# A change to a kernel

A Trainium2 kernel in raw Bass. Each change is traced through the code before it is run; then its result is given, and at the end why.

## The inputs

From the reference program:

~~~python
kernel_name = 'mk_seq_preln_d2_jaxref_r8_6cfa47'
~~~

The reference program's inputs, by name, type and shape:

~~~text
L0_attn_x: float32 [2, 1024, 256]
L0_attn_w_qkv: float32 [768, 256]
L0_attn_w_proj: float32 [256, 256]
L0_attn_b_proj: float32 [256]
L0_ffn_Wg: float32 [2, 256]
L0_ffn_W0a: float32 [512, 256]
L0_ffn_b0a: float32 [512]
L0_ffn_W0b: float32 [256, 512]
L0_ffn_b0b: float32 [256]
L0_ffn_W1a: float32 [512, 256]
L0_ffn_b1a: float32 [512]
L0_ffn_W1b: float32 [256, 512]
L0_ffn_b1b: float32 [256]
L1_attn_Wq: float32 [256, 2048]
L1_attn_bq: float32 [2048]
L1_attn_Wk: float32 [256, 2048]
L1_attn_bk: float32 [2048]
L1_attn_Wv: float32 [256, 2048]
L1_attn_bv: float32 [2048]
L1_attn_Wo: float32 [2048, 256]
L1_attn_bo: float32 [256]
L1_ffn_w1: float32 [1024, 256]
L1_ffn_b1: float32 [1024]
L1_ffn_w2: float32 [256, 1024]
L1_ffn_b2: float32 [256]
~~~

## The kernel

This version passes the check below. Parts that the changes do not touch are left out, as marked.

~~~python
from contextlib import ExitStack
import concourse.bass as bass
from concourse import mybir
from concourse.alu_op_type import AluOpType as ALU
ACT = mybir.ActivationFunctionType
AX = mybir.AxisListType
F32 = mybir.dt.float32
F32R = mybir.dt.float32r
P = 128
B, T, C = 2, 1024, 256
TB = T // P
NT = B * TB
CH = C // P
G = 512
NG = B * T // G
TPG = G // P
EPS_LN = 1e-5
H0, D0 = 8, 32
HPH = P // D0
VW = D0 + 1
NW = P + HPH
EPS_A = 1e-15
H1, D1 = 16, 128
SCALE = float(D1) ** -0.5
QH = 4
QUADS = H1 // QH
KB = B + B * CH
XW = C + 2
F0, F1 = 512, 1024
FT = 4
UNITS = 2 * NG
def hidden(k, g, e):
    return [("H", k, g, e, f) for f in range(FT)]
def outputs(k, g, e):
    return [("Y", k, g, e, q) for q in range(2)]
def weave(main, *extra):
    plan = []
    for n, item in enumerate(main):
        plan.append(item)
        plan += extra[n] if n < len(extra) else []
    return plan
def make_plan():
    plan = [("S", 0, 0), ("W", "qkv"), ("N", 0, 0), ("T", 0, 0), ("S", 0, 1), ("kv", 0), ("N", 0, 1), ("kv", 1), ("vk", 0),
            ("T", 0, 1), ("kv", 2), ("vk", 1), ("kv", 3), ("vk", 2), ("q", 0), ("S", 0, 2), ("kv", 4), ("vk", 3), ("q", 1),
            ("kv", 5), ("vk", 4), ("N", 0, 2), ("q", 2), ("kv", 6), ("vk", 5), ("q", 3), ("S", 0, 3), ("kv", 7), ("vk", 6),
            ("T", 0, 2), ("vk", 7), ("kv", 8), ("bd", 0), ("N", 0, 3), ("W", "proj")]
    plan += weave([("kv", 9), ("vk", 8), ("kv", 10), ("vk", 9), ("kv", 11), ("vk", 10), ("kv", 12), ("vk", 11), ("kv", 13),
                   ("vk", 12), ("kv", 14), ("vk", 13), ("kv", 15), ("vk", 14)],
                  [("nd", 0), ("T", 0, 3)], [("W", "wg"), ("nd", 1)], [("nd", 2)], [("W", "w0a"), ("nd", 3)],
                  [("OT", 0), ("nd", 4)], [("W", "w0b"), ("nd", 5)], [("nd", 6), ("pr", 0)], [("W", "w1a"), ("nd", 7)],
                  [("pr", 1), ("OT", 1)], [("W", "w1b"), ("S", 1, 0)], [("pr", 2)], [("N", 1, 0)], [("pr", 3), ("S", 1, 1)],
                  [("T", 1, 0)])
    plan += [("q", 4), ("vk", 15), ("q", 5), ("bd", 1), ("N", 1, 1), ("gate", 0), ("q", 6), ("mk", 0)]
    plan += weave(hidden(1, 0, 0), [("q", 7)], [("T", 1, 1)], [("nd", 8)], [("nd", 9)])
    plan += weave(hidden(1, 0, 1), [("nd", 10)], [("nd", 11)], [("OT", 2), ("nd", 12)], [("nd", 13)])
    plan += weave(outputs(1, 0, 0), [("pr", 4), ("nd", 14)], [("pr", 5), ("nd", 15), ("gate", 1)])
    plan += weave(hidden(1, 1, 0), [("OT", 3), ("S", 1, 2)], [("pr", 6)], [("N", 1, 2)], [("pr", 7), ("mk", 1)])
    plan += weave(outputs(1, 0, 1), [("S", 1, 3)], [("wo", 0)])
    plan += weave(hidden(1, 1, 1), [("T", 1, 2)], [], [("wo", 1)], [("wo", 2), ("gate", 2)])
    plan += weave(outputs(1, 1, 0), [("N", 1, 3)], [("wo", 3)])
    plan += weave(hidden(1, 2, 0), [], [], [], [("mk", 2), ("wo", 4)])
    plan += weave(outputs(1, 1, 1), [("S", 2, 0)])
    plan += weave(hidden(1, 2, 1), [("T", 1, 3)], [("N", 2, 0)], [("wo", 5)], [("gate", 3)])
    plan += weave(outputs(1, 2, 0), [("R", 2, 0)], [("S", 2, 1)])
    plan += weave(hidden(1, 3, 0), [("wo", 6)], [("N", 2, 1)], [], [("mk", 3)])
    plan += weave(outputs(1, 2, 1), [("wo", 7)], [("R", 2, 1)])
    plan += weave(hidden(1, 3, 1), [("S", 2, 2)], [], [], [("N", 2, 2), ("ws",)])
    plan += weave(outputs(1, 3, 0), [("R", 2, 2)], [("gr", 0)])
    plan += weave(outputs(1, 3, 1), [], [("S", 2, 3), ("gr", 1), ("N", 2, 3), ("qw", "k", 0), ("ev", 0)])
    plan += [("gr", 2), ("R", 2, 3), ("qw", "v", 0), ("gr", 3), ("qw", "q", 0), ("kb", 0, 0), ("ev", 1), ("kb", 0, 1)]
    plan += weave([("kb", 0, i) for i in range(2, KB)], [], [("z", 0, 0)], [("z", 0, 1)])
    plan.append(("qw", "k", 1))
    between = {0: [[("fa", i)] for i in range(4)], 1: [[("ft", i)] for i in range(4)],
               2: [[("ft", 4)], [("ft", 5), ("S", 3, 0)], [("ft", 6)], [("ft", 7), ("N", 3, 0)]]}
    for Q in range(QUADS):
        plan += [("s", Q, 0)] + [("T", 3, 0)] * (Q == QUADS - 1) + [("s", Q, 1)]
        if Q == 1:
            plan.append(("fs",))
        if Q < QUADS - 1:
            bt = between[Q]
            plan += [("kb", Q + 1, 0)] + [("z", Q, 0)] * (Q > 0) + [("kb", Q + 1, 1), ("p", Q, 0)]
            plan += [("z", Q, 1)] * (Q > 0) + [("p", Q, 1), ("t", Q, 0), ("kb", Q + 1, 2), ("z", Q, 2), ("t", Q, 1)]
            plan += [("qw", "q", Q + 1)] + bt[0] + [("z", Q, 3), ("kb", Q + 1, 3), ("o", Q, 0)] + bt[1]
            plan += [("qw", "v", Q + 1), ("kb", Q + 1, 4)] + bt[2] + [("kb", Q + 1, 5)]
            plan += ([("qw", "k", Q + 2)] if Q + 2 < QUADS else []) + [("o", Q, 1)] + bt[3]
    h = hidden(3, 0, 0)
    plan += [("z", 3, 0), h[0], ("p", 3, 0), ("z", 3, 1), h[1], ("p", 3, 1), ("t", 3, 0), ("z", 3, 2), h[2],
             ("t", 3, 1), ("z", 3, 3), h[3], ("o", 3, 0), ("S", 3, 2)]
    plan += weave(hidden(3, 0, 1), [("o", 3, 1), ("N", 3, 2)], [], [("T", 3, 2)])
    plan += outputs(3, 0, 0)
    plan += weave(hidden(3, 2, 0), [("S", 3, 1)], [], [("N", 3, 1)])
    plan += outputs(3, 0, 1)
    plan += weave(hidden(3, 2, 1), [("T", 3, 1)], [("S", 3, 3)])
    plan += weave(outputs(3, 2, 0), [("N", 3, 3)])
# ... lines 95 to 98 left out
PLAN = make_plan()
assert len(set(PLAN)) == len(PLAN)
assert [i[1:] for i in PLAN if i[0] == "S"] == [i[1:] for i in PLAN if i[0] == "N"]
AT = {item: n for n, item in enumerate(PLAN)}
def earlier(kind, item, **fixed):
    return sum(1 for n in PLAN[:AT[item]] if n[0] == kind and all(n[int(k[1:])] == v for k, v in fixed.items()))
def turn(item):
    return earlier("T", item) + earlier("OT", item)
def transformer(nc, x_in, wqkv, wproj, bproj, wg, w0a, b0a, w0b, b0b, w1a, b1a, w1b, b1b,
                wq, wk, wv, wo, bk, bqc, bvc, bo, f1, fb1, f2, fb2, ident_in, out):
    with ExitStack() as ctx:
        def place(name, shape, dt, at):
            where = (at[0] + 31) // 32 * 32
            size = 4
            for n in shape[1:]:
                size *= n
            at[0] = where + size
            return nc.alloc_sbuf_tensor_at(name, shape, dt, offset=where)
        def sem(name):
            return ctx.enter_context(nc.semaphore(name))
# ... lines 119 to 139 left out
        sx = place("sx", [P, CH, B], F32, top)
# ... lines 141 to 148 left out
        xn = place("xn", [P, 2 * TPG, C], F32, [end])
# ... lines 150 to 160 left out
        def ffn_buffers(tag, at):
            hf, hh, hl = place(f"hf{tag}", [P, 2, G], F32, at), [], []
            for e in range(2):
                hh.append(place(f"hh{tag}{e}", [P, FT, G], F32R, at))
                hl.append(place(f"hl{tag}{e}", [P, FT, G], F32R, at))
            return hf, hh, hl
# ... lines 167 to 178 left out
        BD = place("BD", [P, CH, NW], F32, lin)
        BDh = place("BDh", [P, CH, NW], F32R, lin)
        BDl = place("BDl", [P, CH, NW], F32R, lin)
        on = place("on", [P, 2 * TPG, C], F32, lin)
# ... lines 183 to 191 left out
        Rh = place("Rh", [P, CH, 2, B, C], F32R, up)
        Rl = place("Rl", [P, CH, 2, B, C], F32R, up)
# ... lines 194 to 197 left out
        S = place("S", [P, QH, B, D1], F32, ovr)
# ... lines 199 to 229 left out
        FF = {1: ff0, 3: ff1}
        ps = ctx.enter_context(nc.psum_tensor("ps", [P, 8, 512], F32))
# ... lines 232 to 234 left out
        w0_hi = {k: sem(f"{k}_hi") for k in (*wshape, "wg")}
        w0_lo = {k: sem(f"{k}_lo") for k in (*wshape, "wg")}
        ones_set = sem("ones_set")
        dve_chain = sem("dve_chain")
        var_ready, rstd_ready, xn_ready = sem("var_ready"), sem("rstd_ready"), sem("xn_ready")
# ... lines 240 to 243 left out
        nd_filled, o_norm = sem("nd_filled"), sem("o_norm")
# ... lines 245 to 259 left out
        gr_filled, gr_hi, gr_lo = sem("gram_filled"), sem("gram_hi"), sem("gram_lo")
        sx_ready, sx_hi, sx_lo = sem("sx_ready"), sem("sx_hi"), sem("sx_lo")
# ... lines 262 to 270 left out
        def wait(eng, s, v):
            if v > 0:
                eng.wait_ge(s, v)
        def f32(ap):
            return ap.bitcast(F32)
        def x_final(k, g):
            if k == 0:
                return x_in_s[g], 16
            if k == 1:
                return x1_added, 2 * (g + 1)
            if k == 2:
                return y_added[1], 2 * (unit_of(1, g, 1) + 1)
            return o_added, QUADS * (1 + g % 2)
        def unit_of(k, g, e):
            return earlier("H", ("H", k, g, e, 0), _1=k) // FT
        def ring_free(k, g):
            n = earlier("N", ("N", k, g)) - 2
            if n < 0:
                return xn_ready, 0
            k2, g2 = [i[1:] for i in PLAN if i[0] == "N"][n]
            if k2 == 2:
                return xr_lo, g2 + 1
            return xT_filled, CH * (turn(("T", k2, g2)) + 1)
        def buffers_free(eng, k, u):
            if k == 1 and u == 0:
                for w in wshape:
                    eng.wait_ge(w0_lo[w], 1)
            if k == 3 and u == 0:
                for w in "kqv":
                    eng.wait_ge(w_lo[w], QUADS)
                eng.wait_ge(b_filled, KB * QUADS)
            if k == 3 and u == 1:
                eng.wait_ge(s_filled, 2 * QUADS)
                eng.wait_ge(z_filled, QH * QUADS)
        def bias_turn(k, g):
            return sum(1 for n in PLAN[:AT[("N", k, g)] + 1] if n[0] == "N" and n[1] != 1)
        def slot(k, g):
            return earlier("N", ("N", k, g)) % 2
        def span(g):
            return slice(g % 2 * G, (g % 2 + 1) * G)
        def gram_bank(b):
            return 4 if b == 0 else 0
        def key_bank(Q, i):
            return (6 if Q == 0 else 0) + i % 2
        block = ctx.enter_context(nc.Block())
        @block.sync
        def _(sp):
            xv = x_in.rearrange("b (p t) c -> p b t c", p=P)
            def load_x(g):
                sp.dma_start(x[:, g * TPG:(g + 1) * TPG, :],
                             xv[:, g // 2, g % 2 * TPG:(g % 2 + 1) * TPG, :]).then_inc(x_in_s[g], 16)
# ... lines 322 to 327 left out
            load_x(3)
            sp.dma_start(raw0["proj"][:], wproj.rearrange("(c p) n -> p c n", p=P)).then_inc(w0_in["proj"], 16)
            sp.dma_start(wgs[:], wg.rearrange("(c p) n -> p c n", p=P)).then_inc(cst_in, 16)
            for dst, src in ((b0as[:], b0a), (b1as[:], b1a), (fb1s[:], fb1), (bqcs[:], bqc), (bvcs[:], bvc),
                             (rows0[:, 1, :], b0b.partition_broadcast(P)), (rows0[:, 2, :], b1b.partition_broadcast(P)),
                             (rows1[:, 0, :], bo.partition_broadcast(P)), (rows1[:, 1, :], fb2.partition_broadcast(P))):
                sp.dma_start(dst, src).then_inc(cst_in, 16)
            for k, src in (("w0a", w0a), ("w0b", w0b), ("w1a", w1a), ("w1b", w1b)):
                sp.dma_start(raw0[k][:], src.rearrange("(c p) n -> p c n", p=P)).then_inc(w0_in[k], 16)
            wov = wo.rearrange("(s p t) n -> p t s n", s=2, p=P)
            for s in range(2):
                sp.dma_start(woraw[:, :, s * C:(s + 1) * C], wov[:, :, s, :]).then_inc(wo_in, 16)
            def load_quad(k, Q):
                w = {"q": wq, "k": wk, "v": wv}[k]
                wait(sp, w_lo[k], Q)
                sp.dma_start(raw[k][:], w.rearrange("(c p) n -> p c n", p=P)[:, :, Q * 512:(Q + 1) * 512])\
                  .then_inc(raw_in[k], 16)
# ... lines 345 to 365 left out
        def _(pool):
# ... lines 367 to 369 left out
            for item in PLAN:
                kind, *at = item
                if kind == "W":
                    k, = at
                    pool.wait_ge(w0_hi[k], 1)
                    if k == "wg":
                        nc.gpsimd.tensor_tensor(wgp[:, :, 2:4], wgs[:], f32(wgp[:, :, 0:2]),
                                                ALU.subtract).then_inc(w0_lo[k], 1)
                    else:
                        nc.gpsimd.tensor_tensor(wl0[k][:], raw0[k][:], f32(wh0[k][:]),
                                                ALU.subtract).then_inc(w0_lo[k], 1)
                elif kind == "S":
                    n = earlier("S", item)
# ... lines 383 to 385 left out
                elif kind == "N" and at[0] != 1:
                    k, g = at
                    n = earlier("N", item)
                    if n == 0:
                        pool.wait_ge(cst_in, 16 * 11)
                    pool.wait_ge(xn_ready, TPG * (n + 1))
                    row = {0: rows0[:, 0:1, :], 2: rows1[:, 0:1, :], 3: rows1[:, 1:2, :]}[k]
                    xs = x[:, g * TPG:(g + 1) * TPG, :]
                    nc.gpsimd.tensor_tensor(xs, xs, row.to_broadcast([P, TPG, C]), ALU.add).then_inc(biased, 1)
                elif kind == "H":
# ... lines 396 to 403 left out
                    nc.gpsimd.tensor_tensor(hl[u % 2][:, f, :], hf[:, i % 2, :], f32(hh[u % 2][:, f, :]),
                                            ALU.subtract).then_inc(h_lo[k], 1)
                elif kind == "wo":
                    t, = at
                    pool.wait_ge(wo_hi, t + 1)
                    nc.gpsimd.tensor_tensor(wol[:, t, :], woraw[:, t, :], f32(woh[:, t, :]),
                                            ALU.subtract).then_inc(wo_lo, 1)
                elif kind == "R":
                    k, g = at
# ... lines 413 to 415 left out
                    nc.gpsimd.tensor_tensor(xrl[g // 2][:, tiles, 0:C], xn[:, n * TPG:(n + 1) * TPG, :],
                                            f32(xrh[g // 2][:, tiles, 0:C]), ALU.subtract).then_inc(xr_lo, 1)
                elif kind == "qw":
                    k, Q = at
                    pool.wait_ge(w_hi[k], Q + 1)
                    nc.gpsimd.tensor_tensor(wl[k][:], raw[k][:], f32(wh[k][:]), ALU.subtract).then_inc(w_lo[k], 1)
                elif kind == "kb" and at[1] < B * CH:
                    Q, i = at
# ... lines 424 to 426 left out
                    nc.gpsimd.tensor_tensor(Bl[:, b, c, :], Bf[:, n % 2, :], f32(Bh[:, b, c, :]),
                                            ALU.subtract).then_inc(b_lo, 1)
                elif kind == "z":
                    Q, h = at
                    n = QH * Q + h
                    pool.wait_ge(z_hi, n + 1)
                    nc.gpsimd.tensor_tensor(Zl[:, h, :, :], Zf[:, n % 2, :].rearrange("p (b c) -> p b c", b=B),
                                            f32(Zh[:, h, :, :]), ALU.subtract).then_inc(z_lo, 1)
        @block.scalar
        def _(act):
            act.wait_ge(ones_set, 2)
            nc.scalar.activation(ones[:], onesf[:], ACT.Copy).then_inc(ones_set, 1)
            for item in PLAN:
                kind, *at = item
                if kind == "W":
                    k, = at
                    if k == "wg":
                        act.wait_ge(cst_in, 16 * 11)
                        nc.scalar.activation(wgp[:, :, 0:2], wgs[:], ACT.Copy).then_inc(w0_hi[k], 1)
                    else:
                        act.wait_ge(w0_in[k], 16)
                        nc.scalar.activation(wh0[k][:], raw0[k][:], ACT.Copy).then_inc(w0_hi[k], 1)
                elif kind in ("T", "OT"):
                    n = turn(item)
                    for c in range(CH):
# ... lines 452 to 457 left out
                        else:
                            wait(act, pr_filled, 2 * at[0])
                            dst = Oh[:, c, :]
                        nc.scalar.activation(dst, ps[:, 6 + c, :], ACT.Copy).then_inc(xT_hi, 1)
                elif kind == "kv":
                    i, = at
# ... lines 464 to 466 left out
                    nc.scalar.activation(Vh0[:, i % 2, :, 0:D0],
                                         ps[:, i % 2, C:2 * C].rearrange("p (h d) -> p h d", d=D0),
                                         ACT.Copy).then_inc(kv_hi, 1)
                elif kind == "q":
                    i, = at
# ... lines 472 to 474 left out
                elif kind == "bd":
                    act.wait_ge(bd_done, at[0] + 1)
                    nc.scalar.activation(BDh[:], BD[:], ACT.Copy).then_inc(bd_hi, 1)
                elif kind == "H":
                    k, g, e, f = at
# ... lines 480 to 491 left out
                elif kind == "wo":
                    t, = at
                    act.wait_ge(pr_filled, NT // 2)
                    act.wait_ge(wo_in, 32)
                    nc.scalar.activation(woh[:, t, :], woraw[:, t, :], ACT.Copy).then_inc(wo_hi, 1)
                elif kind == "R":
                    k, g = at
                    n = slot(k, g)
                    act.wait_ge(xn_ready, TPG * (earlier("N", ("N", k, g)) + 1))
                    act.wait_ge(h_filled[1], FT * (unit_of(1, g // 2 * 2 + 1, 1) + 1))
                    nc.scalar.activation(xrh[g // 2][:, g % 2 * TPG:(g % 2 + 1) * TPG, 0:C],
                                         xn[:, n * TPG:(n + 1) * TPG, :], ACT.Copy).then_inc(xr_hi, 1)
                elif kind == "ws":
                    act.wait_ge(ws_filled, 1)
                    nc.scalar.activation(wosum[:], ps[:, 4, :].rearrange("p (s c) -> p s c", s=2),
                                         ACT.Copy).then_inc(ws_read, 1)
                elif kind == "ev":
                    b, = at
                    act.wait_ge(gr_filled, b + 1)
                    for c in range(CH):
                        nc.scalar.activation(Gh[:, b, c, :], ps[:, gram_bank(b) + c, 0:C], ACT.Copy).then_inc(gr_hi, 1)
                        nc.scalar.activation(Rh[:, c, :, b, :],
                                             ps[:, gram_bank(b) + 2 + c, :].rearrange("p (s c) -> p s c", s=2),
                                             ACT.Copy).then_inc(gr_hi, 1)
                        if b == B - 1:
                            act.wait_ge(sx_ready, CH * b + c + 1)
                    if b == B - 1:
                        nc.scalar.activation(sxh[:], sx[:].rearrange("p c (b a) -> p c b a", a=1).to_broadcast([P, CH, B, P]),
                                             ACT.Copy).then_inc(sx_hi, 1)
                elif kind == "qw":
                    k, Q = at
                    act.wait_ge(raw_in[k], 16 * (Q + 1))
                    if Q == 0:
                        act.wait_ge(y_filled[1], 2 * UNITS)
                    used, n = {"q": (s_filled, 2 * Q), "k": (b_filled, KB * Q), "v": (z_filled, QH * Q)}[k]
                    wait(act, used, n)
                    nc.scalar.activation(wh[k][:], raw[k][:], ACT.Copy).then_inc(w_hi[k], 1)
                elif kind == "kb" and at[1] < B * CH:
                    Q, i = at
                    n = B * CH * Q + i
                    act.wait_ge(b_taken, KB * Q + i + 1)
                    wait(act, s_filled, 2 * Q)
                    nc.scalar.activation(Bh[:, i // CH, i % CH, :], Bf[:, n % 2, :], ACT.Copy).then_inc(b_hi, 1)
                elif kind == "s":
                    Q, a = at
# ... lines 537 to 541 left out
                elif kind == "z":
# ... lines 543 to 546 left out
                    nc.scalar.activation(Zh[:, h, :, :], Zf[:, n % 2, :].rearrange("p (b c) -> p b c", b=B),
                                         ACT.Copy).then_inc(z_hi, 1)
                elif kind == "t":
                    Q, a = at
                    act.wait_ge(t_filled, 2 * Q + a + 1)
                    wait(act, o_filled, 2 * (Q - 1) + a + 1)
                    nc.scalar.activation(PTh[:, a, :, :, :], ps[:, 6 + a, :].rearrange("p (h b q) -> p h b q", h=2, b=B),
                                         ACT.Copy).then_inc(pt_hi, 1)
                elif kind == "fa":
                    j, = at
# ... lines 557 to 562 left out
        def _(dve):
            chain = [0]
            def link(ins):
                chain[0] += 1
                ins.then_inc(dve_chain, 1)
                dve.wait_ge(dve_chain, chain[0])
# ... lines 569 to 574 left out
            for item in PLAN:
# ... lines 576 to 589 left out
                elif kind == "N":
# ... lines 591 to 594 left out
                    for i in range(TPG):
                        nc.vector.tensor_scalar(xn[:, (n % 2) * TPG + i, :], x[:, g * TPG + i, :],
                                                mv[:, n % 2, i, 0:1], rstd[:, n % 2, i:i + 1],
                                                ALU.subtract, ALU.mult).then_inc(xn_ready, 1)
                elif kind in ("T", "OT"):
                    n = turn(item)
                    for c in range(CH):
# ... lines 602 to 604 left out
                        else:
                            hi, lo = Oh[:, c, :], Ol[:, c, :]
                        nc.vector.tensor_tensor(lo, ps[:, 6 + c, :], f32(hi), ALU.subtract).then_inc(xT_lo, 1)
                elif kind == "kv":
                    i, = at
# ... lines 610 to 612 left out
                    nc.vector.tensor_tensor(Vl0[:, i % 2, :, 0:D0],
                                            ps[:, i % 2, C:2 * C].rearrange("p (h d) -> p h d", d=D0),
                                            f32(Vh0[:, i % 2, :, 0:D0]), ALU.subtract).then_inc(kv_lo, 1)
                elif kind == "q":
                    i, = at
                    h, ch = i % 4 // 2, i % 2
                    dve.wait_ge(q_hi, i + 1)
                    nc.vector.scalar_tensor_tensor(Ql[:, h, ch * G:(ch + 1) * G], ps[:, 4, :], 0.0,
                                                   f32(Qh[:, h, ch * G:(ch + 1) * G]),
                                                   ALU.max, ALU.subtract).then_inc(q_lo, 1)
                elif kind == "bd":
                    b, = at
# ... lines 625 to 633 left out
                    dve.wait_ge(bd_hi, b + 1)
                    nc.vector.tensor_tensor(BDl[:], BD[:], f32(BDh[:]), ALU.subtract).then_inc(bd_lo, 1)
                elif kind == "nd":
                    t, = at
                    dve.wait_ge(nd_filled, t + 1)
                    if t % TPG == 0 and t >= 2 * TPG:
                        dve.wait_ge(xT_filled, CH * (turn(("OT", t // TPG - 2)) + 1))
                    nd = ps[:, 5, 0:CH * NW].rearrange("p (h n) -> p h n", h=CH)
                    wait(dve, o_norm, t)
                    link(nc.vector.tensor_scalar(rd[:, 0, :, :], nd[:, :, P:NW], EPS_A, None, ALU.add))
                    link(nc.vector.reciprocal(rd[:, 1, :, :], rd[:, 0, :, :]))
                    nc.vector.tensor_tensor(
                        on[:, t % (2 * TPG), :].rearrange("p (h r d) -> p h r d", h=CH, r=HPH),
                        nd[:, :, 0:P].rearrange("p h (r d) -> p h r d", r=HPH),
                        rd[:, 1, :, :].rearrange("p h (r a) -> p h r a", a=1).to_broadcast([P, CH, HPH, D0]),
                        ALU.mult).then_inc(o_norm, 1)
                elif kind == "pr":
                    i, = at
# ... lines 652 to 664 left out
                    dve.wait_ge(h_act[k], i + 1)
                    nc.vector.tensor_copy(hh[u % 2][:, f, :], hf[:, i % 2, :]).then_inc(h_hi[k], 1)
                elif kind == "mk":
                    g, = at
                    dve.wait_ge(gate_filled, g + 1)
                    lg = ps[:, 5, 0:4 * TPG].rearrange("p (t e) -> p t e", e=4)
                    t0 = g * TPG
                    link(nc.vector.tensor_copy(mask[:, t0:t0 + TPG, :], lg[:, :, 0:2]))
                    link(nc.vector.tensor_tensor(mask[:, t0:t0 + TPG, :], mask[:, t0:t0 + TPG, :], lg[:, :, 2:4], ALU.add))
                    l0, l1 = mask[:, t0:t0 + TPG, 0], mask[:, t0:t0 + TPG, 1]
                    link(nc.vector.tensor_tensor(l0, l0, l1, ALU.is_ge))
                    nc.vector.tensor_scalar(l1, l0, -1.0, 1.0, ALU.mult, ALU.add).then_inc(mask_ready, 1)
                    dve.wait_ge(mask_ready, g + 1)
                    for m in range(2):
                        for t in range(t0, t0 + TPG):
                            last = nc.vector.scalar_tensor_tensor(x[:, t, :], rows0[:, 1 + m, :], mask[:, t, m:m + 1],
                                                                  x[:, t, :], ALU.mult, ALU.add)
                        link(last)
                elif kind == "Y":
                    k, g, e, q = at
                    u = unit_of(k, g, e)
                    t = g * TPG + 2 * q
                    wait(dve, y_added[k], 2 * (u - 1) + q + 1)
                    dve.wait_ge(y_filled[k], 2 * u + q + 1)
                    if k != 1:
                        dve.wait_ge(biased, bias_turn(k, g))
                    if k == 1:
# ... lines 692 to 695 left out
                                                       ALU.mult, ALU.add).then_inc(y_added[k], 1)
                    else:
                        nc.vector.tensor_tensor(x[:, t:t + 2, :], ps[:, 2 + q, :].rearrange("p (t c) -> p t c", t=2),
                                                x[:, t:t + 2, :], ALU.add).then_inc(y_added[k], 1)
                elif kind == "R" and at[1] % 2 == 0:
                    b = at[1] // 2
                    dve.wait_ge(h_filled[1], FT * (unit_of(1, 2 * b + 1, 1) + 1))
                    one = onesf[:, 0:TB].rearrange("p (t a) -> p t a", a=1)
                    link(nc.vector.tensor_copy(xrh[b][:, :, C:C + 1], one))
                    link(nc.vector.tensor_scalar(xrh[b][:, :, C + 1:XW], one, 0.0, None, ALU.mult))
                    nc.vector.tensor_scalar(xrl[b][:, :, C:XW], onesf[:, 0:2 * TB].rearrange("p (t a) -> p t a", a=2), 0.0,
                                            None, ALU.mult).then_inc(xr_one, 1)
                elif kind == "ev":
                    b, = at
                    dve.wait_ge(gr_filled, b + 1)
                    for c in range(CH):
                        i = 2 * (CH * b + c)
                        dve.wait_ge(gr_hi, i + 1)
                        nc.vector.tensor_tensor(Gl[:, b, c, :], ps[:, gram_bank(b) + c, 0:C], f32(Gh[:, b, c, :]),
                                                ALU.subtract).then_inc(gr_lo, 1)
                        nc.vector.tensor_copy(sx[:, c, b:b + 1], ps[:, gram_bank(b) + c, C:C + 1]).then_inc(sx_ready, 1)
                        dve.wait_ge(gr_hi, i + 2)
                        nc.vector.tensor_tensor(Rl[:, c, :, b, :],
                                                ps[:, gram_bank(b) + 2 + c, :].rearrange("p (s c) -> p s c", s=2),
                                                f32(Rh[:, c, :, b, :]), ALU.subtract).then_inc(gr_lo, 1)
                    if b == B - 1:
                        dve.wait_ge(sx_hi, 1)
                        nc.vector.tensor_tensor(sxl[:], sx[:].rearrange("p c (b a) -> p c b a", a=1).to_broadcast([P, CH, B, P]),
                                                f32(sxh[:]), ALU.subtract).then_inc(sx_lo, 1)
                elif kind == "kb":
                    Q, i = at
                    if Q == 0 and i == 0:
                        dve.wait_ge(bk_in, 16)
                    dve.wait_ge(b_filled, KB * Q + i + 1)
                    row = bkr[:, Q * 512:(Q + 1) * 512]
                    bank = ps[:, key_bank(Q, i), :]
                    if i >= B * CH:
# ... lines 733 to 741 left out
                elif kind == "s":
                    Q, a = at
                    n = 2 * Q + a
                    dve.wait_ge(s_filled, n + 1)
                    dve.wait_ge(b_taken, KB * (Q + 1))
                    wait(dve, t_filled, n - 1)
                    for h in (2 * a, 2 * a + 1):
# ... lines 749 to 779 left out
                elif kind == "t":
                    Q, a = at
                    dve.wait_ge(pt_hi, 2 * Q + a + 1)
                    nc.vector.tensor_tensor(PTl[:, a, :, :, :], ps[:, 6 + a, :].rearrange("p (h b q) -> p h b q", h=2, b=B),
                                            f32(PTh[:, a, :, :, :]), ALU.subtract).then_inc(pt_lo, 1)
                elif kind == "o":
                    Q, a = at
# ... lines 787 to 798 left out
                elif kind == "ft":
# ... lines 800 to 807 left out
                    nc.vector.scalar_tensor_tensor(t, r, thr[:, i:i + 1], neg[:, part], ALU.is_gt,
                                                   ALU.subtract).then_inc(f_tern, 1)
        @block.tensor
        def _(pe):
            mm = nc.tensor.matmul
            def product(dst, terms):
                for i, (a, b) in enumerate(terms):
                    last = mm(dst, a, b, start=(i == 0), stop=(i == len(terms) - 1))
                return last
            def three(ah, al, bh, bl):
                return [(ah, bh), (ah, bl), (al, bh)]
            def x_tile(t):
                s = slice(t % TB * P, (t % TB + 1) * P)
                return [(xTh[t // TB][:, c, s], xTl[t // TB][:, c, s]) for c in range(CH)]
            pe.wait_ge(id_in, 16)
            pe.wait_ge(ones_set, 3)
            for item in PLAN:
                kind, *at = item
                if kind in ("T", "OT"):
                    n = turn(item)
                    if kind == "T":
                        pe.wait_ge(xn_ready, TPG * (earlier("N", ("N", *at)) + 1))
                        src, r = xn, slot(*at)
                        wait(pe, o_added, earlier("o", item))
                    else:
                        pe.wait_ge(o_norm, TPG * (at[0] + 1))
                        src, r = on, at[0] % 2
                    for c in range(CH):
                        wait(pe, xT_lo, CH * (n - 1) + c + 1)
                        for t in range(TPG):
                            last = nc.tensor.transpose(ps[:, 6 + c, t * P:(t + 1) * P],
                                                       src[:, r * TPG + t, c * P:(c + 1) * P], ident[:])
                        last.then_inc(xT_filled, 1)
                elif kind == "kv":
                    i, = at
                    if i == 0:
                        pe.wait_ge(w0_lo["qkv"], 1)
                    if i % TPG == 0:
                        pe.wait_ge(xT_lo, CH * (turn(("T", 0, i // TPG)) + 1))
                    wait(pe, kv_lo, i - 1)
                    terms = []
                    for c, (xh_, xl_) in enumerate(x_tile(i)):
                        terms += three(xh_, xl_, wh0["qkv"][:, c, C:3 * C], wl0["qkv"][:, c, C:3 * C])
# ... lines 851 to 864 left out
                elif kind == "q":
                    i, = at
                    b, h, ch = i // 4, i % 4 // 2, i % 2
                    wait(pe, q_lo, i)
                    wait(pe, x1_added, earlier("pr", item))
                    if i % 4 == 0 and b:
                        pe.wait_ge(o_norm, TB * b)
                    if h == 0:
                        pe.wait_ge(xT_lo, CH * (turn(("T", 0, 2 * b + ch)) + 1))
# ... lines 874 to 878 left out
                elif kind == "nd":
                    t, = at
                    if t % TB == 0:
                        pe.wait_ge(bd_lo, t // TB + 1)
                        pe.wait_ge(q_lo, 4 * (t // TB + 1))
                    wait(pe, o_norm, t)
                    wait(pe, mask_ready, earlier("gate", item))
                    s = slice(t % TB * P, (t % TB + 1) * P)
                    for h in range(CH):
# ... lines 888 to 890 left out
                elif kind == "pr":
                    i, = at
                    if i == 0:
                        pe.wait_ge(w0_lo["proj"], 1)
                    pe.wait_ge(xT_lo, CH * (turn(("OT", i // 2)) + 1))
                    pe.wait_ge(q_lo, earlier("q", item))
                    wait(pe, x1_added, i)
                    for tt in range(2):
# ... lines 899 to 904 left out
                elif kind == "gate":
                    g, = at
                    if g == 0:
                        pe.wait_ge(w0_lo["wg"], 1)
                    pe.wait_ge(xT_lo, CH * (turn(("T", 1, g)) + 1))
                    wait(pe, o_norm, earlier("nd", item))
                    wait(pe, mask_ready, g)
                    for t in range(TPG):
# ... lines 913 to 917 left out
                elif kind == "H":
# ... lines 919 to 922 left out
                    if u < 2 and f == 0:
                        if k == 1:
                            pe.wait_ge(w0_lo[("w0a", "w1a")[e]], 1)
                            pe.wait_ge(kv_lo, NT)
                        else:
                            pe.wait_ge(f_tern, 2 * FT)
                            pe.wait_ge(b_taken, KB * QUADS)
                    wait(pe, h_act[k], i - 1)
                    terms = []
# ... lines 932 to 940 left out
                elif kind == "Y":
# ... lines 942 to 945 left out
                    if u < 2 and q == 0:
                        if k == 1:
                            pe.wait_ge(w0_lo[("w0b", "w1b")[e]], 1)
                            pe.wait_ge(bd_done, B)
                        else:
# ... lines 951 to 987 left out
                            cs = slice(c * P, (c + 1) * P)
                            for bank, rh, rl, w in ((gram_bank(b) + c, xrh[b][:, i, :], xrl[b][:, i, :], XW),
                                                    (gram_bank(b) + 2 + c, woh[:, i, :], wol[:, i, :], 2 * C)):
                                for n, (a, r) in enumerate(three(xrh[b][:, i, cs], xrl[b][:, i, cs], rh, rl)):
                                    last = mm(ps[:, bank, 0:w], a, r, start=(i == 0 and n == 0),
                                              stop=(i == TB - 1 and n == 2))
                    if g % 2:
                        last.then_inc(gr_filled, 1)
                elif kind == "kb":
                    Q, i = at
                    n = KB * Q + i
                    if Q == 0:
                        pe.wait_ge(gr_lo, 2 * CH * (1 if i < CH else B))
                    if i == 0:
                        pe.wait_ge(w_lo["k"], Q + 1)
                    if n == B * CH:
                        pe.wait_ge(sx_lo, 1)
                    wait(pe, b_taken, n - 1)
                    terms = []
                    for c in range(CH):
                        if i >= B * CH:
                            a = (sxh[:, c, i - B * CH, :], sxl[:, c, i - B * CH, :])
                        else:
                            b, cs = i // CH, slice(i % CH * P, (i % CH + 1) * P)
                            a = (Gh[:, b, c, cs], Gl[:, b, c, cs])
# ... lines 1013 to 1019 left out
                    wait(pe, s_ready, n - 1)
                    for h in (2 * a, 2 * a + 1):
                        hs = slice(h * D1, (h + 1) * D1)
                        terms = []
                        for c in range(CH):
                            terms += three(wh["q"][:, c, hs], wl["q"][:, c, hs], Bh[:, :, c, hs], Bl[:, :, c, hs])
                        last = product(ps[:, 2 + a, h % 2 * B * D1:(h % 2 + 1) * B * D1], terms)
                    last.then_inc(s_filled, 1)
                elif kind == "z":
                    Q, h = at
                    n = QH * Q + h
                    pe.wait_ge(w_lo["v"], Q + 1)
                    wait(pe, z_ready, n - 1)
                    wait(pe, thr_ready, earlier("fs", item))
                    hs = slice(h * D1, (h + 1) * D1)
                    terms = []
                    for c in range(CH):
                        r = [m[:, c, h % 2, :, :].rearrange("p b c -> p (b c)") for m in (Rh, Rl)]
                        terms += three(wh["v"][:, c, hs], wl["v"][:, c, hs], *r)
                    product(ps[:, 4 + n % 2, :], terms).then_inc(z_filled, 1)
                elif kind == "t":
                    Q, a = at
                    n = 2 * Q + a
                    pe.wait_ge(p_ready, n + 1)
                    wait(pe, o_added, n - 1)
# ... lines 1045 to 1058 left out
                elif kind == "fs":
                    pe.wait_ge(f_abs, 4)
                    pe.wait_ge(z_ready, earlier("z", item))
                    mm(ps[:, 4, 0:4], onesf[:], asum[:], start=True, stop=True).then_inc(f_sum, 1)
def kernel(**inputs):
# ... lines 1064 to 1083 left out
    for name, v in arrays.items():
        data[f"in_{name}"] = np.ascontiguousarray(v)
        args.append(nc.dram_tensor(f"in_{name}", v.shape, mybir.dt.from_np(v.dtype), kind="ExternalInput").ap())
    args.append(nc.dram_tensor("out", (B, T, C), F32, kind="ExternalOutput").ap())
# ... lines 1088 to 1090 left out
~~~

## The check

Each version is built for the chip and then run in the instruction-level simulator with its race detector on. The run must end, and the outputs must be finite and agree with the reference within bounds. A version can fail by a data race, a semaphore race, a deadlock, NaN or inf, wrong values, a read of memory that it has not written, or a refusal by the build. The simulator fills memory that was never written with NaN and refuses most reads of bytes that still belong to an earlier tile.

## Change 1, to the kernel above

~~~diff
--- before.py
+++ after.py
@@ -43,43 +43,44 @@
     plan = [("S", 0, 0), ("W", "qkv"), ("N", 0, 0), ("T", 0, 0), ("S", 0, 1), ("kv", 0), ("N", 0, 1), ("kv", 1), ("vk", 0),
             ("T", 0, 1), ("kv", 2), ("vk", 1), ("kv", 3), ("vk", 2), ("q", 0), ("S", 0, 2), ("kv", 4), ("vk", 3), ("q", 1),
             ("kv", 5), ("vk", 4), ("N", 0, 2), ("q", 2), ("kv", 6), ("vk", 5), ("q", 3), ("S", 0, 3), ("kv", 7), ("vk", 6),
-            ("T", 0, 2), ("vk", 7), ("kv", 8), ("bd", 0), ("N", 0, 3), ("W", "proj")]
-    plan += weave([("kv", 9), ("vk", 8), ("kv", 10), ("vk", 9), ("kv", 11), ("vk", 10), ("kv", 12), ("vk", 11), ("kv", 13),
+            ("T", 0, 2), ("vk", 7), ("kv", 8), ("bd", 0), ("N", 0, 3), ("W", "proj"), ("kv", 9), ("vk", 8)]
+    plan += weave([("kv", 10), ("vk", 9), ("kv", 11), ("vk", 10), ("kv", 12), ("vk", 11), ("kv", 13),
                    ("vk", 12), ("kv", 14), ("vk", 13), ("kv", 15), ("vk", 14)],
-                  [("nd", 0), ("T", 0, 3)], [("W", "wg"), ("nd", 1)], [("nd", 2)], [("W", "w0a"), ("nd", 3)],
-                  [("OT", 0), ("nd", 4)], [("W", "w0b"), ("nd", 5)], [("nd", 6), ("pr", 0)], [("W", "w1a"), ("nd", 7)],
-                  [("pr", 1), ("OT", 1)], [("W", "w1b"), ("S", 1, 0)], [("pr", 2)], [("N", 1, 0)], [("pr", 3), ("S", 1, 1)],
-                  [("T", 1, 0)])
-    plan += [("q", 4), ("vk", 15), ("q", 5), ("bd", 1), ("N", 1, 1), ("gate", 0), ("q", 6), ("mk", 0)]
-    plan += weave(hidden(1, 0, 0), [("q", 7)], [("T", 1, 1)], [("nd", 8)], [("nd", 9)])
+                  [("nd", 0), ("T", 0, 3)], [("W", "wg"), ("nd", 1)], [("W", "w0a")], [("nd", 2)],
+                  [("W", "w0b")], [("nd", 3)], [("OT", 0), ("W", "w1a"), ("nd", 4)], [("pr", 0), ("W", "w1b"), ("nd", 5)],
+                  [("pr", 1)], [("S", 1, 0), ("nd", 6)], [("N", 1, 0)], [("nd", 7)])
+    plan += [("T", 1, 0), ("vk", 15), ("bd", 1), ("OT", 1), ("gate", 0), ("mk", 0)]
+    plan += weave(hidden(1, 0, 0), [("pr", 2), ("q", 4)], [("pr", 3), ("S", 1, 1), ("q", 5)], [("q", 6), ("N", 1, 1)],
+                  [("q", 7), ("mb", 0)])
+    plan += [("nd", 8), ("T", 1, 1), ("nd", 9)]
     plan += weave(hidden(1, 0, 1), [("nd", 10)], [("nd", 11)], [("OT", 2), ("nd", 12)], [("nd", 13)])
-    plan += weave(outputs(1, 0, 0), [("pr", 4), ("nd", 14)], [("pr", 5), ("nd", 15), ("gate", 1)])
-    plan += weave(hidden(1, 1, 0), [("OT", 3), ("S", 1, 2)], [("pr", 6)], [("N", 1, 2)], [("pr", 7), ("mk", 1)])
+    plan += weave(outputs(1, 0, 0), [("pr", 4), ("nd", 14)], [("pr", 5), ("nd", 15)])
+    plan += weave(hidden(1, 1, 0), [("OT", 3), ("gate", 1), ("S", 1, 2)], [("pr", 6)], [("N", 1, 2)], [("pr", 7), ("mk", 1), ("mb", 1)])
     plan += weave(outputs(1, 0, 1), [("S", 1, 3)], [("wo", 0)])
     plan += weave(hidden(1, 1, 1), [("T", 1, 2)], [], [("wo", 1)], [("wo", 2), ("gate", 2)])
     plan += weave(outputs(1, 1, 0), [("N", 1, 3)], [("wo", 3)])
-    plan += weave(hidden(1, 2, 0), [], [], [], [("mk", 2), ("wo", 4)])
+    plan += weave(hidden(1, 2, 0), [], [], [], [("mk", 2), ("mb", 2), ("wo", 4)])
     plan += weave(outputs(1, 1, 1), [("S", 2, 0)])
     plan += weave(hidden(1, 2, 1), [("T", 1, 3)], [("N", 2, 0)], [("wo", 5)], [("gate", 3)])
     plan += weave(outputs(1, 2, 0), [("R", 2, 0)], [("S", 2, 1)])
-    plan += weave(hidden(1, 3, 0), [("wo", 6)], [("N", 2, 1)], [], [("mk", 3)])
+    plan += weave(hidden(1, 3, 0), [("wo", 6)], [("N", 2, 1)], [], [("mk", 3), ("mb", 3)])
     plan += weave(outputs(1, 2, 1), [("wo", 7)], [("R", 2, 1)])
     plan += weave(hidden(1, 3, 1), [("S", 2, 2)], [], [], [("N", 2, 2), ("ws",)])
     plan += weave(outputs(1, 3, 0), [("R", 2, 2)], [("gr", 0)])
-    plan += weave(outputs(1, 3, 1), [], [("S", 2, 3), ("gr", 1), ("N", 2, 3), ("qw", "k", 0), ("ev", 0)])
-    plan += [("gr", 2), ("R", 2, 3), ("qw", "v", 0), ("gr", 3), ("qw", "q", 0), ("kb", 0, 0), ("ev", 1), ("kb", 0, 1)]
-    plan += weave([("kb", 0, i) for i in range(2, KB)], [], [("z", 0, 0)], [("z", 0, 1)])
+    plan += weave(outputs(1, 3, 1), [], [("S", 2, 3), ("gr", 1), ("N", 2, 3), ("qw", "k", 0), ("evG", 0), ("evR", 0)])
+    plan += [("gr", 2), ("R", 2, 3), ("qw", "v", 0), ("gr", 3), ("qw", "q", 0), ("kb", 0, 0), ("evG", 1), ("kb", 0, 1)]
+    plan += weave([("kb", 0, i) for i in range(2, KB)], [("evR", 1)], [("z", 0, 0)])
     plan.append(("qw", "k", 1))
     between = {0: [[("fa", i)] for i in range(4)], 1: [[("ft", i)] for i in range(4)],
-               2: [[("ft", 4)], [("ft", 5), ("S", 3, 0)], [("ft", 6)], [("ft", 7), ("N", 3, 0)]]}
+               2: [[("ft", 4), ("S", 3, 0)], [("ft", 5), ("N", 3, 0)], [("ft", 6)], [("ft", 7)]]}
     for Q in range(QUADS):
         plan += [("s", Q, 0)] + [("T", 3, 0)] * (Q == QUADS - 1) + [("s", Q, 1)]
         if Q == 1:
             plan.append(("fs",))
         if Q < QUADS - 1:
             bt = between[Q]
-            plan += [("kb", Q + 1, 0)] + [("z", Q, 0)] * (Q > 0) + [("kb", Q + 1, 1), ("p", Q, 0)]
-            plan += [("z", Q, 1)] * (Q > 0) + [("p", Q, 1), ("t", Q, 0), ("kb", Q + 1, 2), ("z", Q, 2), ("t", Q, 1)]
+            plan += [("z", Q, 0)] * (Q > 0) + [("kb", Q + 1, 0), ("p", Q, 0), ("z", Q, 1), ("kb", Q + 1, 1)]
+            plan += [("p", Q, 1), ("t", Q, 0), ("kb", Q + 1, 2), ("z", Q, 2), ("t", Q, 1)]
             plan += [("qw", "q", Q + 1)] + bt[0] + [("z", Q, 3), ("kb", Q + 1, 3), ("o", Q, 0)] + bt[1]
             plan += [("qw", "v", Q + 1), ("kb", Q + 1, 4)] + bt[2] + [("kb", Q + 1, 5)]
             plan += ([("qw", "k", Q + 2)] if Q + 2 < QUADS else []) + [("o", Q, 1)] + bt[3]
@@ -505,17 +506,19 @@
                     act.wait_ge(ws_filled, 1)
                     nc.scalar.activation(wosum[:], ps[:, 4, :].rearrange("p (s c) -> p s c", s=2),
                                          ACT.Copy).then_inc(ws_read, 1)
-                elif kind == "ev":
+                elif kind == "evR":
+                    b, = at
+                    for c in range(CH):
+                        nc.scalar.activation(Rh[:, c, :, b, :],
+                                             ps[:, gram_bank(b) + 2 + c, :].rearrange("p (s c) -> p s c", s=2),
+                                             ACT.Copy).then_inc(gr_hi, 1)
+                elif kind == "evG":
                     b, = at
                     act.wait_ge(gr_filled, b + 1)
                     for c in range(CH):
                         nc.scalar.activation(Gh[:, b, c, :], ps[:, gram_bank(b) + c, 0:C], ACT.Copy).then_inc(gr_hi, 1)
-                        nc.scalar.activation(Rh[:, c, :, b, :],
-                                             ps[:, gram_bank(b) + 2 + c, :].rearrange("p (s c) -> p s c", s=2),
-                                             ACT.Copy).then_inc(gr_hi, 1)
-                        if b == B - 1:
-                            act.wait_ge(sx_ready, CH * b + c + 1)
                     if b == B - 1:
+                        act.wait_ge(sx_ready, B * CH)
                         nc.scalar.activation(sxh[:], sx[:].rearrange("p c (b a) -> p c b a", a=1).to_broadcast([P, CH, B, P]),
                                              ACT.Copy).then_inc(sx_hi, 1)
                 elif kind == "qw":
@@ -674,9 +677,11 @@
                     l0, l1 = mask[:, t0:t0 + TPG, 0], mask[:, t0:t0 + TPG, 1]
                     link(nc.vector.tensor_tensor(l0, l0, l1, ALU.is_ge))
                     nc.vector.tensor_scalar(l1, l0, -1.0, 1.0, ALU.mult, ALU.add).then_inc(mask_ready, 1)
+                elif kind == "mb":
+                    g, = at
                     dve.wait_ge(mask_ready, g + 1)
                     for m in range(2):
-                        for t in range(t0, t0 + TPG):
+                        for t in range(g * TPG, (g + 1) * TPG):
                             last = nc.vector.scalar_tensor_tensor(x[:, t, :], rows0[:, 1 + m, :], mask[:, t, m:m + 1],
                                                                   x[:, t, :], ALU.mult, ALU.add)
                         link(last)
@@ -705,19 +710,21 @@
                     link(nc.vector.tensor_scalar(xrh[b][:, :, C + 1:XW], one, 0.0, None, ALU.mult))
                     nc.vector.tensor_scalar(xrl[b][:, :, C:XW], onesf[:, 0:2 * TB].rearrange("p (t a) -> p t a", a=2), 0.0,
                                             None, ALU.mult).then_inc(xr_one, 1)
-                elif kind == "ev":
+                elif kind == "evR":
+                    b, = at
+                    for c in range(CH):
+                        dve.wait_ge(gr_hi, 2 * CH * b + CH + c + 1)
+                        nc.vector.tensor_tensor(Rl[:, c, :, b, :],
+                                                ps[:, gram_bank(b) + 2 + c, :].rearrange("p (s c) -> p s c", s=2),
+                                                f32(Rh[:, c, :, b, :]), ALU.subtract).then_inc(gr_lo, 1)
+                elif kind == "evG":
                     b, = at
                     dve.wait_ge(gr_filled, b + 1)
                     for c in range(CH):
-                        i = 2 * (CH * b + c)
-                        dve.wait_ge(gr_hi, i + 1)
+                        dve.wait_ge(gr_hi, 2 * CH * b + c + 1)
+                        nc.vector.tensor_copy(sx[:, c, b:b + 1], ps[:, gram_bank(b) + c, C:C + 1]).then_inc(sx_ready, 1)
                         nc.vector.tensor_tensor(Gl[:, b, c, :], ps[:, gram_bank(b) + c, 0:C], f32(Gh[:, b, c, :]),
                                                 ALU.subtract).then_inc(gr_lo, 1)
-                        nc.vector.tensor_copy(sx[:, c, b:b + 1], ps[:, gram_bank(b) + c, C:C + 1]).then_inc(sx_ready, 1)
-                        dve.wait_ge(gr_hi, i + 2)
-                        nc.vector.tensor_tensor(Rl[:, c, :, b, :],
-                                                ps[:, gram_bank(b) + 2 + c, :].rearrange("p (s c) -> p s c", s=2),
-                                                f32(Rh[:, c, :, b, :]), ALU.subtract).then_inc(gr_lo, 1)
                     if b == B - 1:
                         dve.wait_ge(sx_hi, 1)
                         nc.vector.tensor_tensor(sxl[:], sx[:].rearrange("p c (b a) -> p c b a", a=1).to_broadcast([P, CH, B, P]),
@@ -826,15 +833,14 @@
                 if kind in ("T", "OT"):
                     n = turn(item)
                     if kind == "T":
-                        pe.wait_ge(xn_ready, TPG * (earlier("N", ("N", *at)) + 1))
-                        src, r = xn, slot(*at)
+                        rows, done, src, r = xn_ready, TPG * earlier("N", ("N", *at)), xn, slot(*at)
                         wait(pe, o_added, earlier("o", item))
                     else:
-                        pe.wait_ge(o_norm, TPG * (at[0] + 1))
-                        src, r = on, at[0] % 2
+                        rows, done, src, r = o_norm, TPG * at[0], on, at[0] % 2
                     for c in range(CH):
                         wait(pe, xT_lo, CH * (n - 1) + c + 1)
                         for t in range(TPG):
+                            pe.wait_ge(rows, done + t + 1)
                             last = nc.tensor.transpose(ps[:, 6 + c, t * P:(t + 1) * P],
                                                        src[:, r * TPG + t, c * P:(c + 1) * P], ident[:])
                         last.then_inc(xT_filled, 1)
@@ -997,7 +1003,7 @@
                     Q, i = at
                     n = KB * Q + i
                     if Q == 0:
-                        pe.wait_ge(gr_lo, 2 * CH * (1 if i < CH else B))
+                        pe.wait_ge(gr_lo, 2 * CH if i < CH else 3 * CH)
                     if i == 0:
                         pe.wait_ge(w_lo["k"], Q + 1)
                     if n == B * CH:
@@ -1029,6 +1035,8 @@
                     Q, h = at
                     n = QH * Q + h
                     pe.wait_ge(w_lo["v"], Q + 1)
+                    if n == 0:
+                        pe.wait_ge(gr_lo, 2 * CH * B)
                     wait(pe, z_ready, n - 1)
                     wait(pe, thr_ready, earlier("fs", item))
                     hs = slice(h * D1, (h + 1) * D1)
~~~

### Trace

1. The hunks in order.
- make_plan: `("kv", 9), ("vk", 8)` leave the weave. The nd, OT, pr, q, T, W, S and N items move, `mk` splits into `mk` and `mb`, and `ev` splits into `evG` and `evR`. S/N for group 3 and the kb/z order per quad also move.
- ScalarE: `ev` becomes `evR` (Rh, banks gram+2+c, gr_hi) and `evG` (Gh, sxh, sx_ready).
- VectorE: `mb` takes the x update after the mask; `ev` splits; the sx copy now precedes Gl.
- TensorE: T/OT waits per tile on xn_ready or o_norm; `kb` waits gr_lo at 4 or 6; `z` waits gr_lo at 8 for n == 0.

2. Semaphore arithmetic for gr_hi, with CH = 2 and B = 2. ScalarE order is evG0 (+2 → 2), evR0 (→ 4), evG1 (→ 6), evR1 (→ 8). VectorE waits: evG b, 4b+c+1 = 1,2 and 5,6; evR b, 4b+2+c+1 = 3,4 and 7,8. These match. gr_lo on VectorE runs 2, 4, 6, 8 in the same plan order. All increments of each come from one in-order engine.

3. kb in Q 0: i < 2 waits gr_lo 4, which covers Gl0 and Rl0. The other i wait 6, so evG1's Gl writes have finished. The plan places kb(0,0) before evG1, kb(0,1) after it, kb(0,2), then evR1. kb(0,2) needs gr_lo 6, given by evG1. Gh is read as well, and Gl follows Gh by the gr_hi wait. No circular wait.

4. Banks. gram_bank(0)=4: G in 4,5 and R in 6,7. gram_bank(1)=0: G in 0,1 and R in 2,3. key_bank(0,i)=6+i%2. kb(0,0) writes bank 6, which held R of b=0; the wait gr_lo ≥ 4 covers evR0's Rl read of bank 7, and Rh precedes it. kb(0,1) writes bank 7, covered too.

5. Does any writer reach banks 2,3 before evR1 has read them? z uses banks 4+n%2; z(0,0) is n=0, bank 4, and waits gr_lo 8. s writes `ps[:, 2 + a, ...]`, and s(0,0) follows z(0,0) on TensorE in plan order, so its issue follows gr_lo ≥ 8. Key banks for Q=1 are 0 and 1, later still. Banks 4,5 for z: evG0 done. Closed by `pe.wait_ge(gr_lo, 2 * CH * B)`.

6. Is z(0,1) still in the plan? The old weave gave z(0,0) and z(0,1) before the quad loop: `[], [("z", 0, 0)], [("z", 0, 1)]`. The new weave gives `[("evR", 1)], [("z", 0, 0)]`. In the loop, `("z", Q, 0)] * (Q > 0)` and then `("z", Q, 1)` unconditionally, so z(0,1) appears at Q=0 after p(0,0). z(Q,2) and z(Q,3) follow; Q=3 lists its own. All 16 are present once and n is in order.

7. Does p(0,1) precede what it needs? p(Q,a) is elided, but if it uses z it would use heads 2a, 2a+1; the t and o order gives no use of z before o. For Q ≥ 1 z(Q,0) is now before kb(Q+1,0). z waits `z_ready, n - 1`; z_ready comes from VectorE's z in plan order, so z(Q,0) n=4Q needs z_ready ≥ 4Q-1, i.e. z(Q-1,2) evacuated, which is earlier. For n=1, z_ready 0, no wait, but bank 5 held G1 of b=0, read before gr_lo 8.

8. The fs item: it writes bank 4 at Q=1 after s(1,1), waiting `z_ready, earlier("z", item)` = 4. z(1,0), bank 4, waits thr_ready, earlier("fs") = 1. thr_ready is produced at VectorE's fs, before it in plan order. Unchanged relation. fa at Q=0 feeds f_abs 4.

9. sx: on ScalarE evG1 waits sx_ready ≥ 4. VectorE's evG1 copies sx for c=0,1 after gr_hi 5,6, both issued by ScalarE before that wait. VectorE then waits sx_hi 1. No cycle. sx copy and Gh read of the same bank: VectorE waits gr_hi ≥ c+1 for the bank, so ScalarE has left it. Bank c+1 is Gh-read by ScalarE while VectorE is on bank c: distinct banks. evR on ScalarE has no gr_filled wait, but evG(b) precedes it in ScalarE's queue with `act.wait_ge(gr_filled, b + 1)`. VectorE reads after gr_hi.

10. The wosum bank 4 and gr: `ws` precedes gr, unchanged. gr(2) writes banks 0–3 after the outputs of k=1; unchanged position relative to Y. gr(2) comes after evR0 in the plan but uses other banks.

11. Rh/Rl buffers and xr aliases: Rh write now for b=1 is later than kb(0,2); `up` region neighbours are left out. In the passing code Rh was already written after the same gr_filled; later writing is only a hazard if an overlay assumed it earlier. z waits it.

12. T/OT on TensorE: `done + t + 1` for t 0–3; at t=3 it equals TPG*(n+1), the old wait. xn_ready is incremented once per tile by VectorE in order, so tile t of that N is done. o_norm likewise for nd t = 4g+t. Bank writing is gated by xT_lo before the loop. OT now also reads `on` per tile; nd's write of `on` waits for xT_filled of OT g-2. Correct.

13. OT placement against nd. New order: OT0 after nd3, `[("OT", 0), ("W", "w1a"), ("nd", 4)]`; OT1 after nd7; OT needs o_norm 4(g+1), i.e. nd 0–3 for OT0, nd 4–7 for OT1. nd8 waits for xT_filled of OT0: earlier. pr0, pr1 follow OT0; pr2, pr3 follow OT1, in hidden(1,0,0). pr waits `pr_filled` on ScalarE OT: `wait(act, pr_filled, 2 * at[0])`, so OT1 needs pr 0,1 filled; pr1 is earlier. OT2 needs pr 0–3, placed later. OT3 after pr4, pr5. Good.

14. nd against T on VectorE and bank 5. nd uses bank 5, gate uses bank 5. nd waits `mask_ready, earlier("gate")`; gate waits `o_norm, earlier("nd")`. gate0 comes after nd7: o_norm ≥ 8. VectorE reads after gate: mk0, then nd8. gate1 now follows OT3 in hidden(1,1,0), after nd15; mask_ready wait g=1. mk1 is later. No nd follows gate1.

15. kv and nd: nd0 needs bd_lo 1 and q_lo 4. bd0 comes before; q0–3 are earlier. BD overlap: bd1 rewrites BDh/BDl while nd 0–7 use them. bd1 is now after nd7 in the plan, as before; bd's left-out lines contain waits. VectorE reaches bd1 after nd7's reciprocal work, which waits nd_filled 8, so the BD reads of nd 0–7 are complete; ScalarE's BDh write waits bd_done. Closed.

16. q4–q7 now come after bd1 and inside hidden(1,0,0). Q waits `pe.wait_ge(o_norm, TB * b)` = 8, satisfied by nd7. q writes bank 4; pr also appears to share bank 4 by its waits: q waits `x1_added, earlier("pr")` and pr waits `q_lo, earlier("q")`. pr2, q4, pr3, q5 alternate: q4 waits x1_added 3, pr3 waits q_lo 5, q5 waits x1_added 4. VectorE serves pr2, q4, pr3, q5 in that order. The order is consistent. nd8 waits q_lo 8 after q7.

17. q for h=0 reads xT of group 2,3 of k=0, while T(1,0) overwrites xT tiles of b=0 for x_tile? xTh is indexed by t // TB, so T(1,0) writes b=0, and T(1,1) the second half of b=0. T(0,·) b=0 readers are kv0–7 and q0–3, all earlier on TensorE. T(1,2), T(1,3) write b=1, after q7. But ScalarE's write of xT for T(1,1) comes after which waits? Transposes are in TensorE order after q7. T(1,0) now comes after kv15; fine. x_tile for q5/q7 is group 3, T(0,3), present.

18. Hidden buffers: H(1,0,0) starts before q4–q7. The H matmul needs kv_lo ≥ 16 and w0_lo["w0a"]; buffers_free for k=1,u=0 waits every `w0_lo[w]`, including w0b, w1a and w1b, all earlier. Is hf/hh of ff0 overlaid on something still read, such as raw0, which the w0_lo waits suggest? "on", BD, Qh overlays are left out. In the passing code H(1,0,0) ran with q7 and nd8–15 alive, so ff0 does not overlap Qh, BD, on. With vk15 before H as well as before.

19. PSUM banks of H: kv uses banks 0,1 and H waits kv_lo 16. In the passing code q7 (bank 4) ran between H, so bank 4 is free of H. Y uses 2+q and waits bd_done B: vk in 2,3. pr bank: passing code had pr4–7 in H and Y as well.

20. S/N ring. The assertion demands S and N order agree. New S order for k=1: S10, S11, S12, S13; N10, N11, N12, N13. k=3: S30, N30, S32, S31, S33 with N30, N32, N31, N33. Fine. N(1,1) needs x1_added for pr3: x_final = 2*(g+1)=4; S(1,1) sits after pr3. S(1,0) after pr1: x1_added ≥ 2. ring_free for N(1,0): two N earlier is N(0,2); T(0,2) earlier. N(1,1): N(0,3), T(0,3) earlier. N(1,2): N(1,0), T(1,0). Good. Is S(3,0) at Q=2's bt[0] ready? x_final(3,0) = o_added ≥ QUADS*1 = 4.

21. That is o_added for the attention residual. Now S30 is in bt[0], before o(2,0), and N30 in bt[1], after o(2,0). What does S(3,0) wait on? x_final is k=3: QUADS*(1+g%2) = 4 for g=0. For this to be legal, the o items that touch group 0 must number four. `wait(pe, o_added, earlier("o", item))` and `t`'s `o_added, n - 1` count one increment per o item, so 4 means o(0,0) to o(1,1), all before Q=2. The old slots were thus later than the stated dependence. The o body is left out, so its write footprint cannot be checked; x_final is the printed claim.

22. N(3,0) also triggers ring_free on N(2,2): xr_lo ≥ 3, given at R(2,2), long before. The Pool bias add on x group 0 now may overlap o(2,1). That item belongs, like o(3,0) and o(3,1), to the second count of four.

23. mb: mk0's last write to l1 increments mask_ready; mb0 waits it on VectorE before reading mask. mb0 ends hidden(1,0,0), before Y(1,0,0,0), which adds into the same x tiles on VectorE; `link(last)` orders each m pass. N(1,0), the reader of x group 0, precedes mb0 on VectorE, and T(1,0) uses xn. mb1, mb2, mb3 each precede their Y(1,g,0) and follow N(1,g). `g * TPG` equals the old t0. A group's x is not read by N(2,g) until y_added counts are met. Between mk0 and mb0, mask tiles of other groups are untouched.

24. Deadlock pass around gate0: TensorE gate0 waits o_norm 8 and T(1,0)'s xT_lo, both earlier on VectorE; mk0 follows; nd8's mask_ready 1 comes from mk0. T(0,3) still precedes kv12 (second trip of the weave's five entries). The weave has 12 main items and 12 extras, so nothing is dropped; `set(PLAN)` stays unique.

25. Weighing. The riskiest new access is banks 2,3 read and Rh/Rl written late by evR1 while TensorE continues into z and s; `pe.wait_ge(gr_lo, 2 * CH * B)` closes it. The next is the earlier S/N(3,0), closed by x_final's count of four, with o's body unseen. No failure was found; the forecast is a pass, with residual risk in the left-out overlays and waits.

Verdict before the run: it passes the check (chance of passing: 82 in 100).

### Result

The version passed the check.

## Why change 1 passed

A near version failed with a data race:

~~~text
PsumBankConflict: PSUM bank conflict (core 0): Activation READ(ps) and the earlier DVE READ(ps) both use PSUM bank 4, partitions 0-31, and nothing orders them: the earlier instruction is DVE instruction #434 and engine Activation is only synchronized with DVE instructions through #416.
Prior Instruction I-1948 : DVE TensorCopy wait:S[gram_filled]>=1 out=[dt.float32@sx_72_set:[[4, 128], [1, 1]]] in=[dt.float32@ps_set+2304:[[4096, 128], [1, 1]]]  update:S[sx_ready]++1
[cut]
~~~

From that version to this one (the hunks that bear on the fault; 2 others are left out):

~~~diff
--- before.py
+++ after.py
@@ -720,6 +722,6 @@
                     dve.wait_ge(gr_filled, b + 1)
                     for c in range(CH):
+                        dve.wait_ge(gr_hi, 2 * CH * b + c + 1)
                         nc.vector.tensor_copy(sx[:, c, b:b + 1], ps[:, gram_bank(b) + c, C:C + 1]).then_inc(sx_ready, 1)
-                        dve.wait_ge(gr_hi, 2 * CH * b + c + 1)
                         nc.vector.tensor_tensor(Gl[:, b, c, :], ps[:, gram_bank(b) + c, 0:C], f32(Gh[:, b, c, :]),
                                                 ALU.subtract).then_inc(gr_lo, 1)
~~~

In `evG`, two engines read the same Gram bank. ScalarE reads `ps[:, gram_bank(b) + c, 0:C]` into `Gh`. VectorE copies column `C` of that bank into `sx`, then reads the bank again for `Gl`. The change puts the `sx` copy first, so the wait has to stand above it: `dve.wait_ge(gr_hi, 2 * CH * b + c + 1)`. ScalarE's order `evG`, `evR` makes those values 1, 2 for b = 0 and 5, 6 for b = 1, so each `Gh` read has completed before VectorE touches its bank.

The near version has this wait below the copy, and I-1948 shows the result: a DVE TensorCopy whose only printed wait is `S[gram_filled]>=1`. Its source `ps_set+2304` is 4·512 + 256, which is bank 4 at column `C`, so b = 0 and c = 0. The Activation read is likely the `Gh` copy of that bank; the cut message does not print it.

The deciding rule is in the message and in the Trainium skill's PSUM page: two engines on one bank and quadrant collide, reads against reads and disjoint columns included. The old `ev` code also waited on `gr_hi` before the copy, through the `Gl` wait above it. The `mk`/`mb` split also differs between the versions, but the message does not involve it.

The trace in hindsight. The forecast was right. Step 9 decided it: "VectorE waits gr_hi ≥ c+1 for the bank, so ScalarE has left it" names the pair and the line, with 5 and 6 given for b = 1. Step 25 ranked banks 2 and 3 under `evR1` as riskiest; the near run broke at bank 4 instead.

Step 24 is false in "second trip of the weave's five entries": that weave has 12 main items, and `("T", 0, 3)` follows its first, `("kv", 10)`. The order claimed there, before `kv` 12, still holds. Step 1's "S/N for group 3" is a slip as well: the items that move are `("S", 3, 0)` and `("N", 3, 0)`, k = 3 and group 0, as steps 20 to 22 have it.

Steps 7, 11, 18 and 21 leaned on left-out lines: the `p` body, the overlays and the `o` footprint. The pass shows no fault there in the simulator; the chip is not run.

To carry over. When a PSUM read is moved up within a branch, check that the wait separating it from another engine's read of the same bank moves above it, even if both only read and their columns differ.
